# A change to a kernel

A Trainium2 kernel in raw Bass. Each change is traced through the code before it is run; then its result is given, and at the end why.

## The inputs

From the reference program:

~~~python
kernel_name = 'mk_seq_postln_d1_jaxref_r8_f2b1ae'
~~~

The reference program's inputs, by name, type and shape:

~~~text
L0_attn_hidden_states: float32 [2, 512, 512]
L0_attn_w_in: float32 [1284, 512]
L0_attn_conv_w: float32 [768, 4]
L0_attn_conv_b: float32 [768]
L0_attn_A_log: float32 [4]
L0_attn_D: float32 [4]
L0_attn_dt_bias: float32 [4]
L0_attn_w_out: float32 [512, 512]
L0_attn_ln1_w: float32 [512]
L0_attn_ln2_w: float32 [512]
L0_attn_gate_w: float32 [1792, 512]
L0_attn_up_w: float32 [1792, 512]
L0_attn_down_w: float32 [512, 1792]
L0_ffn_w_gate: float32 [1376, 512]
L0_ffn_w_up: float32 [1376, 512]
L0_ffn_w_down: float32 [512, 1376]
~~~

## The kernel

This version passes the check below. Parts that the changes do not touch are left out, as marked.

~~~python
from contextlib import ExitStack
import numpy as np
import concourse.bass as bass
from concourse import mybir
F32 = mybir.dt.float32
F32R = mybir.dt.float32r
BF16 = mybir.dt.bfloat16
FP8 = mybir.dt.float8e4
ALU = mybir.AluOpType
ACT = mybir.ActivationFunctionType
P = 128
NB, L, D = 2, 512, 512
KD = D // P
NC = L // P
NT = NB * NC
H = 4
NX = 2 + H
NZ = H
TAPS = 4
FM = 1792 // P
I = 1376
FF = -(-I // P)
NIN = (NX + NZ) // 2
EPS = 1e-5
RAW = 2 * KD * P
SCAN_ACT = 6
FILL = 8
NPRE = 11
def build_schedule():
    steps, loads = [], []
    def load(kind, *which):
        loads.append((kind, *which))
        return ("load", len(loads) - 1)
    def scan_parts(b):
        parts = []
        for r in range(NC + 2):
            state = [("state", b, r - 1)] if 1 <= r <= NC else []
            enter = [("chunk", b, r)] if r < NC else []
            norm = [("norm2", b, r - 2)] if r >= 2 else []
            decay = [("decay", b, r)] if r < NC else []
            if r + 1 < NC:
                decay.append(("until", b, r + 1))
            leave = [("outproj", b, r - 1)] if 1 <= r <= NC else []
            turn = [("turn2", b, r - 2)] if r >= 2 else []
            parts += [([], state + enter, norm), (decay, turn + leave, [])]
        return parts
    steps += [("norm1", t) for t in range(NC)]
    steps += [("turn1", 0), ("turn1", 1), ("prepare",), ("turn1", 2), ("turn1", 3), load("in", 0)]
    steps += [("norm1", 4), ("norm1", 5), ("dt", 0), load("in", 1), ("norm1", 6), ("norm1", 7)]
    steps.append(load("in", 2))
    parts = scan_parts(0)
    for j in range(NX + NZ):
        before, after, last = parts.pop(0) if j >= NX + NZ - 2 else ([], [], [])
        steps += before + [("inproj", 0, j)]
        if j in (0, 2):
            steps.append(load("in", 3 + j // 2))
        if j == 6:
            steps.append(("until", 0, 0))
        if 1 <= j <= NC:
            steps.append(("turn1", NC + j - 1))
        if 2 <= j < NX + 2:
            steps.append(("silu", 0, j - 2))
        if j in (5, 6):
            steps.append(load("out", j - 5))
        if j == NX + NZ - 2:
            steps.append(("dt", 1))
        if j == NX + NZ - 1:
            steps.append(("dtturn", 1))
        steps += after + [("conv", 0, j)] + last
        if j == 5:
            steps.append(("dtturn", 0))
    sums = [("sumgu", f) for f in range(FF)] + [("sumdn", p) for p in range(FF // 2 + 1)]
    later = scan_parts(1)
    for j in range(NX + NZ):
        before, after, last = parts.pop(0)
        if j >= NX + NZ - 2:
            early, middle, _ = later.pop(0)
            before, after = before + early, after + middle
        convolve = j < NX and j % 2 == 1
        steps += before + ([("conv", 1, j - 1)] if convolve else []) + [("inproj", 1, j)] + after
        steps += ([("conv", 1, j)] if convolve else []) + last
        if j in (2, 4, 6):
            steps += [("silu", 1, j - 2), ("silu", 1, j - 1)]
        if j in (0, 1, 2, 3, 5, 7):
            steps.append(load(*sums.pop(0)))
        if j >= NX + NZ - 2:
            steps.append(load("ga", j - (NX + NZ - 2)))
        if j == NX:
            steps.append(("until", 1, 0))
    assert not parts
    for s in range(NX + NZ):
        before, after, last = later.pop(0)
        first, second = [("p1", s)], [("p2", s - 1)] if s >= 1 else []
        turned = [c for kind, *_, c in after if kind == "turn2"]
        if s == NX + NZ - 1:
            steps += before + first + after + [("thigh", NC - 1), ("tlow", NC - 1)] + second + [("gsplit", 0)]
        elif s == SCAN_ACT:
            steps += before + second + after + first + last
        elif s == 0:
            steps += before + after + first + last
        elif turned and s < NX + NZ - 3:
            steps += before + first + [("turn2", 1, *turned), ("thigh", *turned)] + second
            steps += [step for step in after if step[0] != "turn2"] + [("tlow", *turned)] + last
        else:
            steps += before + first
            for step in after:
                steps.append(step)
                if step[0] == "turn2":
                    steps.append(("thigh", step[2]))
            steps += second + [("tlow", c) for c in turned] + last
        if s + 2 < NPRE:
            steps.append(load("ga", s + 2))
        if s in (0, 2, 4, 6):
            steps.append(load(*sums.pop(0)))
        if s == NX + NZ - 2:
            steps.append(load("gb", 0))
    steps += [("p1", NPRE - 1), ("p2", NPRE - 2), load("gb", 1), ("p2", NPRE - 1)]
    assert not later and NPRE == NX + NZ + 1
    tern = [("qgu", f) for f in range(FF)] + [("qdn", p) for p in range(FF // 2 + 1)]
    def ternary():
        which = tern.pop(0)
        halves = 1 if which == ("qdn", FF // 2) and FF % 2 else 2
        return [load(*which)], [("quant", which, i) for i in range(halves)]
    filler = {1: NPRE, 3: NPRE + 1, 5: NPRE + 2}
    halves = []
    for f in range(FM):
        steps.append(("p6", f))
        if f >= 1:
            steps += [("m1", f - 1), ("p4", f - 1)]
        if f + 1 < FM:
            steps.append(("gsplit", f + 1))
        if f + 2 < FM:
            steps.append(load("gb", f + 2))
        if f == FM - 1:
            steps.append(load("dn", 0))
        if f + 1 in filler:
            steps.append(load("ga", filler[f + 1]))
        steps.append(("p5", f))
        if f == FM - 1:
            steps += [("act", 0, 0), ("act", 0, 1)]
        if f in filler:
            steps.append(("p1", filler[f]))
        steps.append(("p7", f))
        if f < NPRE:
            steps.append(("silu0", f))
        steps.append(("p3", f))
        if f in filler:
            steps.append(("p2", filler[f]))
        if sums:
            steps.append(load(*sums.pop(0)))
        if f == 7:
            steps.append(("scales",))
        if f in (8, 10, 12):
            loads_now, halves = ternary()
            steps += loads_now
        if f >= 8:
            steps.append(halves.pop(0))
    steps += [("p4", FM - 1), load("dn", 1), ("m1", FM - 1)]
    for f in range(FM):
        if f % 2 == 0 and f // 2 + 2 < FM // 2:
            steps.append(load("dn", f // 2 + 2))
# ... lines 162 to 185 left out
    for b in range(NB):
        for f in range(FF):
# ... lines 188 to 193 left out
                steps.append(("qcvdn", dn_wide.pop(0)))
            if f >= 1:
                steps.append(("inter", b, f - 1))
            if tern and f in (2, 4):
                loads_now, halves = ternary()
                steps += loads_now
            if b == 0 and halves:
# ... lines 201 to 209 left out
SCHEDULE, LOADS = build_schedule()
RAW_SLOTS = 3
DN_EARLY = 9
GA_SLOTS = 3
A22_SLOTS = 3
ACT_SLOTS = 4
WARM_UP = 30
KEEP_WARM = {1: 11, 2: 8, 3: 9}
IN_ON_DVE = 2
INPROJ = [n for n, w in enumerate(LOADS) if w[0] == "in"]
SPLITS = [n for n, w in enumerate(LOADS) if w[0] == "out"]
PRODUCTS = [s for s in SCHEDULE if s[0] in ("p1", "p2", "p3", "p4", "p5", "p6", "p7")]
# ... lines 222 to 224 left out
        kind, at = s[0], s[1:]
# ... lines 226 to 231 left out
        elif kind in ("p6", "p3"):
# ... lines 233 to 239 left out
        elif kind in ("turn1", "ln1t", "scales", "dtturn"):
# ... lines 241 to 245 left out
        elif kind in ("outproj", "turn2", "ffndown"):
# ... lines 247 to 250 left out
JOBS_A, JOBS_B = psum_jobs()
JOB_A, JOB_B = {j: n for n, j in enumerate(JOBS_A)}, {j: n for n, j in enumerate(JOBS_B)}
BY_PRODUCTS = ("al", "p3", "p5", "p6", "p74")
DONE_A = [j for j in JOBS_A if j[0] not in BY_PRODUCTS]
DONE_B = [j for j in JOBS_B if j[0] not in BY_PRODUCTS]
def layer_kernel(nc, hidden, w_in, w_dt, conv_w, conv_b, a_log, d_skip, dt_bias, w_out, ln1_w, ln2_w,
                 w_gu, w_dn, f_gu, f_dn, out):
    with ExitStack() as ctx:
        def sb(name, shape, dt=F32, scope=ctx):
            return scope.enter_context(nc.sbuf_tensor(name, shape, dt))
        def sem(name):
            return ctx.enter_context(nc.semaphore(name))
        x = sb("x", [P, NT, D])
        xT_h = sb("xT_h", [P, KD, NB * L], F32R)
        xT_l = sb("xT_l", [P, KD, NB * L], F32R)
# ... lines 266 to 278 left out
        rstd = sb("rstd", [P, 4 * NT])
# ... lines 280 to 295 left out
        def overlay(*tiles):
            scope, end, made = ExitStack(), 0, []
            for name, offset, shape, dt in tiles:
                if offset > end:
                    sb(f"up_to_{name}", [P, (offset - end) // 4], F32, scope)
                made.append(sb(name, shape, dt, scope))
                end = offset + int(np.prod(shape[1:])) * {F32: 4, F32R: 4, BF16: 2, FP8: 1}[dt]
            scope.close()
            return made
# ... lines 305 to 317 left out
        xn, ln1_sb, wdt = overlay(("xn", 61440, [P, NT, D], F32), ("ln1_sb", 77824, [P, D], F32),
                                  ("wdt", 79872, [P, KD, P], F32R))
        tT_h, tT_l, alpha, act, beta, a22, wsum, u_t, v_t, c12, q8 = overlay(
            ("tT_h", 0, [P, 3, 2, L], F32R), ("tT_l", 12288, [P, 3, 2, L], F32R),
            ("alpha", 24576, [P, GA_SLOTS, 2, L], F32R), ("act", 36864, [P, FM, 2, L], F32),
            ("beta", 94208, [P, 2, 2, RAW], F32R), ("a22", 110592, [P, A22_SLOTS, 2, 2 * P], F32R),
            ("wsum", 116736, [P, 2, RAW], F32), ("u_t", 124928, [P, 2, L], F32), ("v_t", 129024, [P, L], F32),
            ("c12", 131072, [P, L], F32), ("q8", 133120, [P, FF, RAW], FP8))
# ... lines 326 to 333 left out
        psA = ctx.enter_context(nc.psum_tensor("psA", [P, 4, 512], F32))
        psB = ctx.enter_context(nc.psum_tensor("psB", [P, 4, 512], F32))
# ... lines 336 to 353 left out
        b_done = sem("b_done")
        a_free = [sem(f"a_free{i}") for i in range(4)]
        b_free = [sem(f"b_free{i}") for i in range(4)]
        sq_ready = sem("sq_ready")
        rstd_ready = sem("rstd_ready")
        nrm_ready = sem("nrm_ready")
        xTh_ready = sem("xTh_ready")
        aexp_ready = sem("aexp_ready")
        dte_in = sem("dte_in")
        dte_out = sem("dte_out")
# ... lines 364 to 407 left out
        dve_chain = sem("dve_chain")
        pool_chain = sem("pool_chain")
        def bank_a(job):
            return psA[:, JOB_A[job] % 4, :]
        def bank_b(job):
            return psB[:, JOB_B[job] % 4, :]
        def freed_a(job):
            return a_free[JOB_A[job] % 4], JOB_A[job] // 4 + 1
        def freed_b(job):
            return b_free[JOB_B[job] % 4], JOB_B[job] // 4 + 1
        def done_a(job):
            return a_done, DONE_A.index(job) + 1
        def done_b(job):
            return b_done, DONE_B.index(job) + 1
        def done_p(kind, f):
            return p_done, PRODUCTS.index((kind, f)) + 1
        def bank_of(job):
            return bank_a(job) if job in JOB_A else bank_b(job)
        def freed(job):
            return freed_a(job) if job in JOB_A else freed_b(job)
        def completed(job):
            return done_a(job) if job in JOB_A else done_b(job)
        def turned_b1(c):
            return bank_b(("turn2", 1, c)).rearrange("p (k q) -> p k q", k=KD)
        def heads(tile):
            return tile.rearrange("p (h q) -> p h q", h=H)
        def chunk(c):
            return slice(c * P, (c + 1) * P)
        def load_number(*load):
            return LOADS.index(load)
        def split_count(*load):
            return SPLITS.index(load_number(*load)) + 1
        def in_split(i):
            return (in_low_ready, i + 1) if i < IN_ON_DVE else (in_low_late, i + 1 - IN_ON_DVE)
        def dn_place(f):
            if f >= DN_EARLY:
                return dn_late, f - DN_EARLY
            return dn_early, (f + 6) % 8 if f < 8 else f
        def dn_tile(f):
            tile, slot = dn_place(f)
            return tile[:, slot, 0, :], tile[:, slot, 1, :]
        def dn_parts(p):
            (tile, slot), (other, _) = dn_place(2 * p), dn_place(2 * p + 1)
            if tile is other:
                return [(slice(0, RAW), tile[:, slot:slot + 2, 0, :], tile[:, slot:slot + 2, 1, :])]
            return [(slice(0, D), tile[:, slot:slot + 1, 0, :], tile[:, slot:slot + 1, 1, :]),
                    (slice(D, RAW), other[:, 0:1, 0, :], other[:, 0:1, 1, :])]
        def dn_place_free(p):
            if p == 0:
                return done_p("p2", FM - 1)
            if p == 1:
                return done_p("p5", FM - 1)
            return freed_a(("p74", FM - 1))
        def by_tile(columns):
            return columns.rearrange("p (t d) -> p t d", d=D)
        def raw_arrived(eng, n):
            eng.wait_ge(raw_loaded[n % RAW_SLOTS], 16 * (n // RAW_SLOTS + 1))
        def split_parts(n):
            kind, *at = LOADS[n]
            if kind == "in":
                return win_h[:, at[0], :], win_l[:, at[0], :]
            return wout_h[:, at[0], :], wout_l[:, at[0], :]
        def down_used(n):
            b, f = divmod(n, FM)
            if f == FM - 1:
                return completed(("down", b, NC - 1))
            return act_free, (FM - 1) * b + f + 1
        TERN = [n for n, w in enumerate(LOADS) if w[0] in ("qgu", "qdn")]
        SUMS = [n for n, w in enumerate(LOADS) if w[0] in ("sumgu", "sumdn")]
        TURNS = [s for s in SCHEDULE if s[0] in ("turn1", "ln1t") or s[:2] == ("turn2", 0)]
        NORMS = [s for s in SCHEDULE if s[0] in ("norm1", "outproj", "ln1", "ln2")]
        N_CONST = 16 * 6
        def norm_number(step):
            return NORMS.index(step)
        def tile_of(step):
            return step[1] if len(step) == 2 else NC * step[1] + step[2]
# ... lines 484 to 498 left out
        def sum_parts(n):
            return 2 if LOADS[n][0] == "sumgu" else down_width(LOADS[n][1]) // D
        def down_width(p):
            return RAW if 2 * p + 1 < FF else D
# ... lines 503 to 505 left out
            def load_x(t):
                sp.dma_start(x[:, t, :], hidden[t]).then_inc(x_loaded[t], 16)
# ... lines 508 to 536 left out
        def _(pool):
            chain = [0]
            def link(ins):
                chain[0] += 1
                ins.then_inc(pool_chain, 1)
                pool.wait_ge(pool_chain, chain[0])
            def reciprocal_deviation(step, mean_square, factor):
                i = norm_number(step)
                link(nc.gpsimd.tensor_scalar(var[:, i:i + 1], mean_square, factor, EPS, ALU.mult, ALU.add))
                nc.gpsimd.tensor_tensor(rstd[:, i:i + 1], var[:, i:i + 1], minus_half[:], ALU.pow)\
                    .then_inc(rstd_ready, 1)
# ... lines 548 to 561 left out
            def prepare():
                pool.wait_ge(consts_loaded, N_CONST)
                pool.wait_ge(wdt_ready, 2)
                nc.gpsimd.tensor_tensor(wdt[:, :, H:2 * H], wdt_raw[:], wdt[:, :, 0:H].bitcast(F32), ALU.subtract)\
                    .then_inc(wdt_ready, 1)
                nc.gpsimd.tensor_tensor(heads(diag_d[:]), ident[:].unsqueeze(1).to_broadcast([P, H, P]),
                                        dskip_sb[:].unsqueeze(2).to_broadcast([P, H, P]), ALU.mult)\
                    .then_inc(diag_ready, 1)
            def low_part_of_input(n):
                high, low = split_parts(n)
                pool.wait_ge(in_high_ready, INPROJ.index(n) + 1)
                raw_arrived(pool, n)
                nc.gpsimd.tensor_tensor(low, raw[:, n % RAW_SLOTS, :], high.bitcast(F32), ALU.subtract)\
                    .then_inc(in_low_late, 1)
            def weight_sums(n):
                f = LOADS[n][1]
                raw_arrived(pool, n)
                if f == 0:
                    pool.wait_ge(*done_b(("outproj", NB - 1, NC - 1)))
                a11, a12, a21, a22_raw = (raw[:, n % RAW_SLOTS, 2 * P * i:2 * P * (i + 1)] for i in range(4))
                s3, s4, s2, s1 = (wsum[:, f % 2, 2 * P * i:2 * P * (i + 1)] for i in range(4))
                link(nc.gpsimd.tensor_tensor(s1, a21, a22_raw, ALU.add))
                nc.gpsimd.tensor_tensor(s2, s1, a11, ALU.subtract).then_inc(wsum_ready, 1)
                nc.gpsimd.tensor_tensor(s3, a11, a21, ALU.subtract)
                pool.wait_ge(wsum_ready, 2 * f + 1)
                nc.gpsimd.tensor_tensor(s4, a12, s2, ALU.subtract).then_inc(wsum_ready, 1)
            def low_parts_of_sums(f):
                for i, cols in enumerate((slice(RAW // 2, RAW), slice(0, RAW // 2))):
                    pool.wait_ge(gb_high, 2 * f + i + 1)
                    nc.gpsimd.tensor_tensor(beta[:, f % 2, 1, cols], wsum[:, f % 2, cols],
                                            beta[:, f % 2, 0, cols].bitcast(F32), ALU.subtract).then_inc(gb_low, 1)
            def up_to_query(t):
                b, c = t // NC, t % NC
                pool.wait_ge(dt_ready, b + 1)
                if t >= 1:
                    last = ((t - 1) // NC, (t - 1) % NC)
                    pool.wait_ge(*done_b(("csb" if last[1] > 0 else "seg", *last)))
                for to, part in ((until_h, adt_h), (until_l, adt_l)):
                    nc.gpsimd.tensor_tensor(
                        heads(to[:]), tri[:].unsqueeze(1).to_broadcast([P, H, P]),
                        part[:, b, H * c:H * c + H].bitcast(F32).unsqueeze(2).to_broadcast([P, H, P]),
                        ALU.mult).then_inc(until_ready, 1)
                if t >= 1:
                    pool.wait_ge(dt_taken, t)
                nc.gpsimd.tensor_tensor(heads(dt_until[:]), tri[:].unsqueeze(1).to_broadcast([P, H, P]),
                                        dtT[:, b, H * c:H * c + H].unsqueeze(2).to_broadcast([P, H, P]), ALU.mult)\
                    .then_inc(dt_until_ready, 1)
            for step in SCHEDULE:
                kind, at = step[0], step[1:]
                if kind == "load" and LOADS[at[0]][0] == "out":
                    n = at[0]
                    high, low = split_parts(n)
                    pool.wait_ge(high_ready, SPLITS.index(n) + 1)
                    raw_arrived(pool, n)
                    nc.gpsimd.tensor_tensor(low, raw[:, n % RAW_SLOTS, :], high.bitcast(F32), ALU.subtract)\
# ... lines 617 to 621 left out
                elif kind == "norm1":
                    pool.wait_ge(sq_ready, at[0] + 1)
                    reciprocal_deviation(step, sq[:, at[0]:at[0] + 1], 1.0 / D)
                elif kind == "prepare":
                    prepare()
                elif kind == "load" and at[0] in INPROJ[IN_ON_DVE:]:
                    low_part_of_input(at[0])
                elif kind == "until":
                    up_to_query(tile_of(step))
                elif kind == "decay":
                    b, c = at
                    t = NC * b + c
                    if c < NC - 1:
                        i = (NC - 1) * b + c
                        pool.wait_ge(wend_ready, i + 1)
                        pool.wait_ge(*freed_b(("xb", b, c)))
                        if i >= 1:
                            before = (b, c - 1) if c else (b - 1, NC - 2)
                            pool.wait_ge(*done_b(("st", *before)))
                        nc.gpsimd.tensor_tensor(heads(xs[:]), xnbn[:, 0:P].unsqueeze(1).to_broadcast([P, H, P]),
                                                wend[:, t % 2, :].unsqueeze(2).to_broadcast([P, H, P]), ALU.mult)\
                            .then_inc(xs_ready, 1)
                    if c > 0:
                        i = (NC - 1) * b + c - 1
                        pool.wait_ge(*freed_b(("csb", b, c)))
                        pool.wait_ge(xbc_ready, NX * (b + 1))
                        nc.gpsimd.tensor_tensor(heads(ecs[:]), heads(ecs[:]), xbc[b][:, 2:NX, chunk(c)], ALU.mult)\
                            .then_inc(cs_scaled, 1)
                    pool.wait_ge(*freed_b(("cb", b, c)))
                    pool.wait_ge(diag_ready, 1)
                    nc.gpsimd.tensor_tensor(decay[:], decay[:], diag_d[:], ALU.add).then_inc(att_ready, 1)
                elif kind == "outproj":
                    t = tile_of(step)
                    i = NT + t
                    pool.wait_ge(sq_ready, i + 1)
                    reciprocal_deviation(step, sq[:, i:i + 1], 1.0 / D)
                    pool.wait_ge(*freed_b(step))
# ... lines 659 to 672 left out
        def _(s):
            def prepare():
                s.wait_ge(consts_loaded, N_CONST)
                s.wait_ge(wdt_ready, 1)
                nc.scalar.activation(wdt[:, :, 0:H], wdt_raw[:], ACT.Copy).then_inc(wdt_ready, 1)
                nc.scalar.activation(aneg[:], alog_sb[:], ACT.Exp).then_inc(aexp_ready, 1)
            sums = 0
            for step in SCHEDULE:
# ... lines 681 to 709 left out
                elif kind == "load" and LOADS[at[0]][0] == "ga":
# ... lines 711 to 715 left out
                    else:
                        s.wait_ge(*done_p("p2", f - GA_SLOTS))
                    nc.scalar.activation(alpha[:, f % GA_SLOTS, 0, :], raw[:, n % RAW_SLOTS, 0:KD * P], ACT.Copy)\
                        .then_inc(ga_high, 1)
                elif kind == "load" and LOADS[at[0]][0] == "gb":
# ... lines 721 to 723 left out
                    if f < A22_SLOTS:
                        s.wait_ge(*done_b(("outproj", NB - 1, NC - 1)))
                    else:
                        s.wait_ge(*done_p("p4", f - A22_SLOTS))
                    nc.scalar.activation(a22[:, f % A22_SLOTS, 0, :], raw[:, n % RAW_SLOTS, RAW - 2 * P:RAW], ACT.Copy)\
                        .then_inc(a22_high, 1)
# ... lines 730 to 741 left out
                        .then_inc(sq_ready, 1)
                elif kind == "prepare":
                    prepare()
                elif kind == "thigh":
                    c = at[0]
                    s.wait_ge(t_ready, 2 * c + 1)
                    nc.scalar.activation(tT_h[:, 0:2, :, chunk(c)], t_f[:, 0:2], ACT.Copy).then_inc(t_high, 1)
                    s.wait_ge(t_ready, 2 * c + 2)
                    nc.scalar.activation(xT_h[:, 0:2, chunk(NC + c)], t_f[:, 3], ACT.Copy)
                    nc.scalar.activation(xT_h[:, 2:4, chunk(NC + c)], turned_b1(c)[:, 2:4, :], ACT.Copy)
                    nc.scalar.activation(tT_h[:, 2, :, chunk(c)], t_f[:, 2], ACT.Copy).then_inc(t_high, 1)
                elif kind in ("turn1", "ln1t") or step[:2] == ("turn2", 0):
                    t = tile_of(step)
                    s.wait_ge(*done_b(step))
                    if kind == "turn2":
                        nc.scalar.activation(xT_f[:, :, chunk(t)], bank_b(step).rearrange("p (k q) -> p k q", k=KD),
                                             ACT.Copy)
                    nc.scalar.activation(xT_h[:, :, chunk(t)], bank_b(step).rearrange("p (k q) -> p k q", k=KD),
                                         ACT.Copy).then_inc(xTh_ready, 1)
                elif kind == "dt":
                    b = at[0]
                    s.wait_ge(*done_a(("dt", b)))
                    nc.scalar.activation(nrm[0:2 * H, b, :], bank_a(("dt", b))[0:2 * H, :], ACT.Copy)\
                        .then_inc(freed_a(("dt", b))[0], 1)
                elif kind == "dtturn":
                    b = at[0]
                    s.wait_ge(dte_in, b + 1)
                    nc.scalar.activation(dtw[:, 2, :], dtw[:, 1, :], ACT.Exp).then_inc(dte_out, 1)
                    s.wait_ge(dtl_in, b + 1)
                    nc.scalar.activation(dtw[:, 4, :], dtw[:, 3, :], ACT.Ln).then_inc(dtl_out, 1)
                elif kind == "inproj":
                    b, j = at
# ... lines 774 to 785 left out
                elif kind == "chunk":
                    b, c = at
                    t = NC * b + c
                    s.wait_ge(*done_b(("xb", b, c)))
                    if t >= 1:
                        s.wait_ge(*done_b(("y", (t - 1) // NC, (t - 1) % NC)))
                    nc.scalar.activation(xnbn[:], bank_b(("xb", b, c))[:, 0:2 * P], ACT.Copy)\
                        .then_inc(freed_b(("xb", b, c))[0], 1)
                    s.wait_ge(*done_b(("seg", b, c)))
                    nc.scalar.activation(decay[:], bank_b(("seg", b, c)), ACT.Exp)\
                        .then_inc(freed_b(("seg", b, c))[0], 1)
                    if c > 0:
                        job = ("csb", b, c)
                        s.wait_ge(*done_b(job))
                        nc.scalar.activation(gend[:, t % 2, :], heads(bank_b(job))[:, :, P - 1], ACT.Exp)\
                            .then_inc(gend_ready, 1)
# ... lines 802 to 856 left out
                elif kind == "ffn":
# ... lines 858 to 861 left out
                    if n >= 2:
                        s.wait_ge(*freed_a(("fu", (n - 2) // FF, (n - 2) % FF)))
                    nc.scalar.activation(gate_t[:, n % 2, :], bank_a(job), ACT.Copy).then_inc(freed_a(job)[0], 1)
                elif kind == "inter":
                    b, f = at
                    n = FF * b + f
                    s.wait_ge(*freed_a(("fu", b, f)))
                    nc.scalar.activation(int_h[:, f, :], prod_t[:, n % 2, :], ACT.Copy).then_inc(inth_ready, 1)
        @block.vector
        def _(v):
            chain = [0]
            def link(ins):
                chain[0] += 1
                ins.then_inc(dve_chain, 1)
                v.wait_ge(dve_chain, chain[0])
            def turned(step):
                n = TURNS.index(step)
                t = tile_of(step)
                v.wait_ge(xTh_ready, n + 1)
                nc.vector.tensor_tensor(xT_l[:, :, chunk(t)], bank_b(step).rearrange("p (k q) -> p k q", k=KD),
                                        xT_h[:, :, chunk(t)].bitcast(F32), ALU.subtract)\
                    .then_inc(freed_b(step)[0], 1)
            def statistics(t, i):
                link(nc.vector.bn_stats(bn6[:, i % 2, :], x[:, t, :]))
                nc.vector.bn_aggr(mv[:, i, :], bn6[:, i % 2, :]).then_inc(bn_ready, 1)
            for step in SCHEDULE:
                kind, at = step[0], step[1:]
                if kind == "norm1":
                    t = at[0]
                    v.wait_ge(rstd_ready, norm_number(step) + 1)
                    if t == 0:
                        v.wait_ge(ln1_loaded, 16)
                    v.wait_ge(x_loaded[t], 16)
                    nc.vector.scalar_tensor_tensor(out=xn[:, t, :], in0=x[:, t, :],
                                                   scalar=rstd[:, norm_number(step):norm_number(step) + 1],
                                                   in1=ln1_sb[:], op0=ALU.mult, op1=ALU.mult).then_inc(nrm_ready, 1)
                elif kind == "turn2" and at[0] == 1:
                    c = at[1]
                    b12, b22 = turned_b1(c)[:, 0:2, :], turned_b1(c)[:, 2:4, :]
                    v.wait_ge(*done_b(step))
                    link(nc.vector.tensor_tensor(t_f[:, 0], b12, xT_f[:, 0:2, chunk(c)], ALU.subtract))
                    nc.vector.tensor_tensor(t_f[:, 1], b22, t_f[:, 0], ALU.subtract).then_inc(t_ready, 1)
                    v.wait_ge(t_ready, 2 * c + 1)
                    nc.vector.tensor_tensor(t_f[:, 3], t_f[:, 1], xT_f[:, 0:2, chunk(c)], ALU.subtract)
                    nc.vector.tensor_tensor(t_f[:, 2], xT_f[:, 2:4, chunk(c)], t_f[:, 1], ALU.subtract)\
                        .then_inc(t_ready, 1)
                elif kind == "tlow":
                    c = at[0]
                    v.wait_ge(t_high, 2 * c + 1)
                    nc.vector.tensor_tensor(tT_l[:, 0:2, :, chunk(c)], t_f[:, 0:2],
                                            tT_h[:, 0:2, :, chunk(c)].bitcast(F32), ALU.subtract).then_inc(t_low, 1)
                    v.wait_ge(t_high, 2 * c + 2)
                    nc.vector.tensor_tensor(xT_l[:, 0:2, chunk(NC + c)], t_f[:, 3],
                                            xT_h[:, 0:2, chunk(NC + c)].bitcast(F32), ALU.subtract)
                    job = ("turn2", 1, c)
                    nc.vector.tensor_tensor(xT_l[:, 2:4, chunk(NC + c)], turned_b1(c)[:, 2:4, :],
                                            xT_h[:, 2:4, chunk(NC + c)].bitcast(F32), ALU.subtract)\
                        .then_inc(freed_b(job)[0], 1)
                    nc.vector.tensor_tensor(tT_l[:, 2, :, chunk(c)], t_f[:, 2],
                                            tT_h[:, 2, :, chunk(c)].bitcast(F32), ALU.subtract).then_inc(t_low, 1)
                elif kind == "load" and LOADS[at[0]][0] == "ga":
                    n = at[0]
# ... lines 924 to 946 left out
                elif kind == "dtturn":
                    b = at[0]
                    v.wait_ge(*done_b(step))
                    v.wait_ge(aexp_ready, 1)
                    by_chunk = "p (c h) -> p c h"
# ... lines 952 to 958 left out
                    v.wait_ge(*freed_b(step))
                    nc.vector.scalar_tensor_tensor(out=dtw[:, 1, :], in0=dtw[:, 0, :], scalar=-1.0, in1=dtw[:, 0, :],
                                                   op0=ALU.mult, op1=ALU.min).then_inc(dte_in, 1)
                    v.wait_ge(dte_out, b + 1)
                    nc.vector.tensor_scalar(dtw[:, 3, :], dtw[:, 2, :], 1.0, None, ALU.add).then_inc(dtl_in, 1)
                    v.wait_ge(dtl_in, b + 1)
                    link(nc.vector.scalar_tensor_tensor(out=dtw[:, 5, :], in0=dtw[:, 3, :], scalar=-1.0,
                                                        in1=dtw[:, 2, :], op0=ALU.add, op1=ALU.subtract))
                    link(nc.vector.tensor_scalar(dtw[:, 6, :], dtw[:, 3, :], -0.5, 1.5, ALU.mult, ALU.add))
                    link(nc.vector.tensor_tensor(dtw[:, 5, :], dtw[:, 5, :], dtw[:, 6, :], ALU.mult))
                    v.wait_ge(dtl_out, b + 1)
                    link(nc.vector.tensor_tensor(dtw[:, 7, :], dtw[:, 4, :], dtw[:, 5, :], ALU.subtract))
                    link(nc.vector.scalar_tensor_tensor(out=dtT[:, b, :], in0=dtw[:, 0, :], scalar=0.0,
                                                        in1=dtw[:, 7, :], op0=ALU.max, op1=ALU.add))
# ... lines 973 to 991 left out
                elif kind == "decay":
# ... lines 993 to 995 left out
                    v.wait_ge(dt_until_ready, t + 1)
                    nc.vector.tensor_tensor(decay[:], decay[:], dt_until[:], ALU.mult).then_inc(dt_taken, 1)
                    v.wait_ge(dt_taken, t + 1)
                    if c < NC - 1:
# ... lines 1000 to 1062 left out
                    nc.vector.tensor_tensor(v_t[:], bank_b(("p5", f)), u_t[:, f % 2, :], ALU.add).then_inc(v_ready, 1)
# ... lines 1064 to 1067 left out
                    nc.vector.tensor_tensor(bank_b(("p5", f)), bank_a(("p74", f)), v_t[:], ALU.add)\
# ... lines 1069 to 1078 left out
                    nc.vector.tensor_tensor(act[:, f, 1, :], bank_b(("p5", f)), c12[:], ALU.mult)\
# ... lines 1080 to 1179 left out
        def _(pe):
            def open_a(job):
                if JOB_A[job] >= 4:
                    pe.wait_ge(a_free[JOB_A[job] % 4], JOB_A[job] // 4)
                return bank_a(job)
            def open_b(job):
                if JOB_B[job] >= 4:
                    pe.wait_ge(b_free[JOB_B[job] % 4], JOB_B[job] // 4)
                return bank_b(job)
            def split_product(ps, parts, low_weights):
                for i, (sh, _, mh, ml) in enumerate(parts):
                    nc.tensor.matmul(ps, sh, mh, start=i == 0, stop=False)
                    nc.tensor.matmul(ps, sh, ml, start=False, stop=False)
                if low_weights:
                    pe.wait_ge(*low_weights)
                for i, (_, sl, mh, _) in enumerate(parts):
                    done = nc.tensor.matmul(ps, sl, mh, start=False, stop=i == len(parts) - 1)
                return done
            def product(ps, weights, moving, opens, low_weights):
# ... lines 1199 to 1208 left out
                nc.tensor.matmul(ps, weights[:, 1, chunk(1)], high[:, 1, :], start=False, stop=True,
                                 skip_group_check=not opens).then_inc(p_done, 1)
            def moving_x(b, k):
                return xT_h[:, k:k + 2, b * L:(b + 1) * L], xT_l[:, k:k + 2, b * L:(b + 1) * L]
            def moving_t(i):
                return tT_h[:, i], tT_l[:, i]
            def sum_weights(f, i):
                return beta[:, f % 2, :, 2 * P * i:2 * P * (i + 1)]
            def turn(step, tile):
                ps = open_b(step)
                for k in range(KD):
                    done = nc.tensor.transpose(ps[:, chunk(k)], tile[:, chunk(k)], ident[:])
                done.then_inc(b_done, 1)
            def seq(tile, k, b):
                return tile[:, k, b * L:(b + 1) * L]
            pe.wait_ge(consts_ready, 1)
            def keep_warm(n):
                for _ in range(n):
                    nc.tensor.transpose(psA[:, 3, 0:P], ident[:], ident[:])
            keep_warm(WARM_UP)
            for step in SCHEDULE:
                kind, at = step[0], step[1:]
                if kind == "turn1":
                    pe.wait_ge(nrm_ready, at[0] + 1)
                    turn(step, xn[:, at[0], :])
                    keep_warm(KEEP_WARM.get(at[0], 0))
                elif kind == "turn2":
                    t = tile_of(step)
                    pe.wait_ge(nrm_ready, NT + t + 1)
                    turn(step, nrm2)
                elif kind == "ln1t":
                    pe.wait_ge(ln1_ready, at[0] + 1)
                    turn(step, x[:, at[0], :])
                elif kind == "dt":
                    b = at[0]
                    pe.wait_ge(xTh_ready, TURNS.index(("turn1", NC * b + NC - 1)) + 1)
                    pe.wait_ge(wdt_ready, 3)
                    ps = open_a(("dt", b))
                    for k in range(KD):
                        nc.tensor.matmul(ps, wdt[:, k, :], seq(xT_h, k, b), start=k == 0, stop=False)
                    for c in range(NC):
                        pe.wait_ge(*freed_b(("turn1", NC * b + c)))
                    for k in range(KD):
                        done = nc.tensor.matmul(ps, wdt[:, k, :], seq(xT_l, k, b), start=False, stop=k == KD - 1)
                    done.then_inc(a_done, 1)
                elif kind == "dtturn":
                    b = at[0]
                    pe.wait_ge(*freed_a(("dt", b)))
                    ps = open_b(step)
                    for c in range(NC):
# ... lines 1259 to 1261 left out
                elif kind == "inproj":
                    b, j = at
                    for c in range(NC if j == 0 else 0):
                        pe.wait_ge(*freed_b(("turn1", NC * b + c)))
                    pe.wait_ge(in_high_ready, j // 2 + 1)
                    ps = open_a(("in", b, j))
# ... lines 1268 to 1396 left out
def _columns(w, per):
    n_out, n_in = w.shape
    a = w.reshape(n_out // (per * P), per * P, n_in // P, P)
    return np.ascontiguousarray(a.transpose(0, 3, 2, 1)).reshape(n_out // (per * P), P, -1)
def _gate_up(gate, up):
    return np.ascontiguousarray(np.concatenate([_columns(gate, 1), _columns(up, 1)], axis=2))
def _down(w):
    n_out, n_in = w.shape
    a = w.T.reshape(n_in // (2 * P), 2, P, n_out)
    return np.ascontiguousarray(a.transpose(0, 2, 1, 3)).reshape(n_in // (2 * P), P, 2 * n_out)
def kernel(**inputs):
# ... lines 1408 to 1413 left out
    def padded(w, axis, tiles):
        pad = [(0, 0), (0, 0)]
        pad[axis] = (0, tiles * P - w.shape[axis])
        return np.pad(w, pad)
# ... lines 1418 to 1436 left out
    args = [nc.dram_tensor(f"in_{k}", v.shape, mybir.dt.from_np(v.dtype), kind="ExternalInput").ap()
            for k, v in arrays.items()]
    out = nc.dram_tensor("out", (NT, P, D), F32, kind="ExternalOutput").ap()
# ... lines 1440 to 1443 left out
~~~

## The check

Each version is built for the chip and then run in the instruction-level simulator with its race detector on. The run must end, and the outputs must be finite and agree with the reference within bounds. A version can fail by a data race, a semaphore race, a deadlock, NaN or inf, wrong values, a read of memory that it has not written, or a refusal by the build. The simulator fills memory that was never written with NaN and refuses most reads of bytes that still belong to an earlier tile.

## Change 1, to the kernel above

~~~diff
--- before.py
+++ after.py
@@ -46,18 +46,25 @@
         return parts
     steps += [("norm1", t) for t in range(NC)]
     steps += [("turn1", 0), ("turn1", 1), ("prepare",), ("turn1", 2), ("turn1", 3), load("in", 0)]
-    steps += [("norm1", 4), ("norm1", 5), ("dt", 0), load("in", 1), ("norm1", 6), ("norm1", 7)]
-    steps.append(load("in", 2))
+    steps += [("dt", 0), load("in", 1), load("in", 2)]
     parts = scan_parts(0)
     for j in range(NX + NZ):
         before, after, last = parts.pop(0) if j >= NX + NZ - 2 else ([], [], [])
         steps += before + [("inproj", 0, j)]
+        if j < 3:
+            steps.append((("dtturn", "dtlog", "dtend")[j], 0))
+        if j == 0:
+            steps += [("norm1", 4), ("norm1", 5)]
+        if j == 1:
+            steps += [("norm1", 6), ("norm1", 7)]
         if j in (0, 2):
             steps.append(load("in", 3 + j // 2))
-        if j == 6:
+        if 1 <= j <= NC:
+            steps.append(("scale1", NC + j - 1))
+        if j == 5:
             steps.append(("until", 0, 0))
-        if 1 <= j <= NC:
-            steps.append(("turn1", NC + j - 1))
+        if 3 <= j < NC + 3:
+            steps.append(("turn1", NC + j - 3))
         if 2 <= j < NX + 2:
             steps.append(("silu", 0, j - 2))
         if j in (5, 6):
@@ -65,10 +72,8 @@
         if j == NX + NZ - 2:
             steps.append(("dt", 1))
         if j == NX + NZ - 1:
-            steps.append(("dtturn", 1))
+            steps += [("dtturn", 1), ("dtlog", 1)]
         steps += after + [("conv", 0, j)] + last
-        if j == 5:
-            steps.append(("dtturn", 0))
     sums = [("sumgu", f) for f in range(FF)] + [("sumdn", p) for p in range(FF // 2 + 1)]
     later = scan_parts(1)
     for j in range(NX + NZ):
@@ -78,43 +83,48 @@
             before, after = before + early, after + middle
         convolve = j < NX and j % 2 == 1
         steps += before + ([("conv", 1, j - 1)] if convolve else []) + [("inproj", 1, j)] + after
+        if j == 0:
+            steps.append(("dtend", 1))
         steps += ([("conv", 1, j)] if convolve else []) + last
         if j in (2, 4, 6):
             steps += [("silu", 1, j - 2), ("silu", 1, j - 1)]
         if j in (0, 1, 2, 3, 5, 7):
             steps.append(load(*sums.pop(0)))
-        if j >= NX + NZ - 2:
-            steps.append(load("ga", j - (NX + NZ - 2)))
+        if j == NX + NZ - 1:
+            steps += [load("ga", 0), load("ga", 1)]
         if j == NX:
             steps.append(("until", 1, 0))
     assert not parts
+    later_work = []
     for s in range(NX + NZ):
         before, after, last = later.pop(0)
         first, second = [("p1", s)], [("p2", s - 1)] if s >= 1 else []
+        alpha = [load("ga", s + 2)] if s + 2 < NPRE else []
+        if s in (0, 2, 4, 6):
+            alpha.append(load(*sums.pop(0)))
         turned = [c for kind, *_, c in after if kind == "turn2"]
         if s == NX + NZ - 1:
-            steps += before + first + after + [("thigh", NC - 1), ("tlow", NC - 1)] + second + [("gsplit", 0)]
-        elif s == SCAN_ACT:
-            steps += before + second + after + first + last
-        elif s == 0:
-            steps += before + after + first + last
-        elif turned and s < NX + NZ - 3:
-            steps += before + first + [("turn2", 1, *turned), ("thigh", *turned)] + second
-            steps += [step for step in after if step[0] != "turn2"] + [("tlow", *turned)] + last
+            steps += before + first + after + [("thigh", NC - 1), ("tbank", NC - 1), ("tlow", NC - 1)] + second
+            assert not later_work
+        elif s % 2 == 0:
+            if s == 0:
+                steps += after + later_work + first
+            elif s == SCAN_ACT:
+                steps += second + after + later_work + first
+            else:
+                steps += first + after + later_work + second
+            steps += last + alpha
+            later_work = []
         else:
+            assert not before or before[0][0] == "decay"
             steps += before + first
-            for step in after:
-                steps.append(step)
-                if step[0] == "turn2":
-                    steps.append(("thigh", step[2]))
-            steps += second + [("tlow", c) for c in turned] + last
-        if s + 2 < NPRE:
-            steps.append(load("ga", s + 2))
-        if s in (0, 2, 4, 6):
-            steps.append(load(*sums.pop(0)))
+            for c in turned:
+                steps += [("turn2", 1, c), ("thigh", c), ("tbank", c)]
+            steps += second + [step for step in after if step[0] != "turn2"] + last
+            later_work = [("tlow", c) for c in turned] + alpha
         if s == NX + NZ - 2:
             steps.append(load("gb", 0))
-    steps += [("p1", NPRE - 1), ("p2", NPRE - 2), load("gb", 1), ("p2", NPRE - 1)]
+    steps += [("p1", NPRE - 1), ("gsplit", 0), ("p2", NPRE - 2), load("gb", 1), ("p2", NPRE - 1)]
     assert not later and NPRE == NX + NZ + 1
     tern = [("qgu", f) for f in range(FF)] + [("qdn", p) for p in range(FF // 2 + 1)]
     def ternary():
@@ -129,33 +139,35 @@
             steps += [("m1", f - 1), ("p4", f - 1)]
         if f + 1 < FM:
             steps.append(("gsplit", f + 1))
+        steps.append(("p5", f))
         if f + 2 < FM:
             steps.append(load("gb", f + 2))
-        if f == FM - 1:
-            steps.append(load("dn", 0))
-        if f + 1 in filler:
-            steps.append(load("ga", filler[f + 1]))
-        steps.append(("p5", f))
-        if f == FM - 1:
-            steps += [("act", 0, 0), ("act", 0, 1)]
         if f in filler:
             steps.append(("p1", filler[f]))
         steps.append(("p7", f))
         if f < NPRE:
             steps.append(("silu0", f))
+        if f == FM - 1:
+            steps.append(("act", 0, 0))
         steps.append(("p3", f))
+        if f == FM - 2:
+            steps.append(load("dn", 0))
+        if f == FM - 1:
+            steps.append(("act", 0, 1))
+        if f + 1 in filler:
+            steps.append(load("ga", filler[f + 1]))
         if f in filler:
             steps.append(("p2", filler[f]))
         if sums:
             steps.append(load(*sums.pop(0)))
         if f == 7:
             steps.append(("scales",))
-        if f in (8, 10, 12):
+        if f in (8, 10):
             loads_now, halves = ternary()
             steps += loads_now
-        if f >= 8:
+        if 8 <= f < 12:
             steps.append(halves.pop(0))
-    steps += [("p4", FM - 1), load("dn", 1), ("m1", FM - 1)]
+    steps += [("m1", FM - 1), ("p4", FM - 1), load("dn", 1)]
     for f in range(FM):
         if f % 2 == 0 and f // 2 + 2 < FM // 2:
             steps.append(load("dn", f // 2 + 2))
@@ -194,7 +206,7 @@
                 steps.append(("qcvdn", dn_wide.pop(0)))
             if f >= 1:
                 steps.append(("inter", b, f - 1))
-            if tern and f in (2, 4):
+            if tern and f in (0, 2, 4):
                 loads_now, halves = ternary()
                 steps += loads_now
             if b == 0 and halves:
@@ -357,6 +369,9 @@
         sq_ready = sem("sq_ready")
         rstd_ready = sem("rstd_ready")
         nrm_ready = sem("nrm_ready")
+        scaled = sem("scaled")
+        scaled_nrm = sem("scaled_nrm")
+        t_bank = sem("t_bank")
         xTh_ready = sem("xTh_ready")
         aexp_ready = sem("aexp_ready")
         dte_in = sem("dte_in")
@@ -622,6 +637,10 @@
                 elif kind == "norm1":
                     pool.wait_ge(sq_ready, at[0] + 1)
                     reciprocal_deviation(step, sq[:, at[0]:at[0] + 1], 1.0 / D)
+                elif kind == "scale1":
+                    t = at[0]
+                    pool.wait_ge(scaled, t - NC + 1)
+                    nc.gpsimd.tensor_tensor(xn[:, t, :], xn[:, t, :], ln1_sb[:], ALU.mult).then_inc(scaled_nrm, 1)
                 elif kind == "prepare":
                     prepare()
                 elif kind == "load" and at[0] in INPROJ[IN_ON_DVE:]:
@@ -742,13 +761,19 @@
                         .then_inc(sq_ready, 1)
                 elif kind == "prepare":
                     prepare()
+                elif kind == "scale1":
+                    t = at[0]
+                    i = norm_number(("norm1", t))
+                    s.wait_ge(rstd_ready, i + 1)
+                    nc.scalar.activation(xn[:, t, :], x[:, t, :], ACT.Copy, scale=rstd[:, i:i + 1]).then_inc(scaled, 1)
                 elif kind == "thigh":
                     c = at[0]
                     s.wait_ge(t_ready, 2 * c + 1)
+                    nc.scalar.activation(xT_h[:, 2:4, chunk(NC + c)], turned_b1(c)[:, 2:4, :], ACT.Copy)\
+                        .then_inc(t_bank, 1)
                     nc.scalar.activation(tT_h[:, 0:2, :, chunk(c)], t_f[:, 0:2], ACT.Copy).then_inc(t_high, 1)
                     s.wait_ge(t_ready, 2 * c + 2)
                     nc.scalar.activation(xT_h[:, 0:2, chunk(NC + c)], t_f[:, 3], ACT.Copy)
-                    nc.scalar.activation(xT_h[:, 2:4, chunk(NC + c)], turned_b1(c)[:, 2:4, :], ACT.Copy)
                     nc.scalar.activation(tT_h[:, 2, :, chunk(c)], t_f[:, 2], ACT.Copy).then_inc(t_high, 1)
                 elif kind in ("turn1", "ln1t") or step[:2] == ("turn2", 0):
                     t = tile_of(step)
@@ -767,6 +792,8 @@
                     b = at[0]
                     s.wait_ge(dte_in, b + 1)
                     nc.scalar.activation(dtw[:, 2, :], dtw[:, 1, :], ACT.Exp).then_inc(dte_out, 1)
+                elif kind == "dtlog":
+                    b = at[0]
                     s.wait_ge(dtl_in, b + 1)
                     nc.scalar.activation(dtw[:, 4, :], dtw[:, 3, :], ACT.Ln).then_inc(dtl_out, 1)
                 elif kind == "inproj":
@@ -888,6 +915,8 @@
                 kind, at = step[0], step[1:]
                 if kind == "norm1":
                     t = at[0]
+                    if t >= NC:
+                        continue
                     v.wait_ge(rstd_ready, norm_number(step) + 1)
                     if t == 0:
                         v.wait_ge(ln1_loaded, 16)
@@ -905,6 +934,13 @@
                     nc.vector.tensor_tensor(t_f[:, 3], t_f[:, 1], xT_f[:, 0:2, chunk(c)], ALU.subtract)
                     nc.vector.tensor_tensor(t_f[:, 2], xT_f[:, 2:4, chunk(c)], t_f[:, 1], ALU.subtract)\
                         .then_inc(t_ready, 1)
+                elif kind == "tbank":
+                    c = at[0]
+                    job = ("turn2", 1, c)
+                    v.wait_ge(t_bank, c + 1)
+                    nc.vector.tensor_tensor(xT_l[:, 2:4, chunk(NC + c)], turned_b1(c)[:, 2:4, :],
+                                            xT_h[:, 2:4, chunk(NC + c)].bitcast(F32), ALU.subtract)\
+                        .then_inc(freed_b(job)[0], 1)
                 elif kind == "tlow":
                     c = at[0]
                     v.wait_ge(t_high, 2 * c + 1)
@@ -913,10 +949,6 @@
                     v.wait_ge(t_high, 2 * c + 2)
                     nc.vector.tensor_tensor(xT_l[:, 0:2, chunk(NC + c)], t_f[:, 3],
                                             xT_h[:, 0:2, chunk(NC + c)].bitcast(F32), ALU.subtract)
-                    job = ("turn2", 1, c)
-                    nc.vector.tensor_tensor(xT_l[:, 2:4, chunk(NC + c)], turned_b1(c)[:, 2:4, :],
-                                            xT_h[:, 2:4, chunk(NC + c)].bitcast(F32), ALU.subtract)\
-                        .then_inc(freed_b(job)[0], 1)
                     nc.vector.tensor_tensor(tT_l[:, 2, :, chunk(c)], t_f[:, 2],
                                             tT_h[:, 2, :, chunk(c)].bitcast(F32), ALU.subtract).then_inc(t_low, 1)
                 elif kind == "load" and LOADS[at[0]][0] == "ga":
@@ -959,6 +991,8 @@
                     v.wait_ge(*freed_b(step))
                     nc.vector.scalar_tensor_tensor(out=dtw[:, 1, :], in0=dtw[:, 0, :], scalar=-1.0, in1=dtw[:, 0, :],
                                                    op0=ALU.mult, op1=ALU.min).then_inc(dte_in, 1)
+                elif kind == "dtlog":
+                    b = at[0]
                     v.wait_ge(dte_out, b + 1)
                     nc.vector.tensor_scalar(dtw[:, 3, :], dtw[:, 2, :], 1.0, None, ALU.add).then_inc(dtl_in, 1)
                     v.wait_ge(dtl_in, b + 1)
@@ -966,6 +1000,10 @@
                                                         in1=dtw[:, 2, :], op0=ALU.add, op1=ALU.subtract))
                     link(nc.vector.tensor_scalar(dtw[:, 6, :], dtw[:, 3, :], -0.5, 1.5, ALU.mult, ALU.add))
                     link(nc.vector.tensor_tensor(dtw[:, 5, :], dtw[:, 5, :], dtw[:, 6, :], ALU.mult))
+                elif kind == "dtend":
+                    b = at[0]
+                    by_chunk = "p (c h) -> p c h"
+                    chunks_heads = [P, NC, H]
                     v.wait_ge(dtl_out, b + 1)
                     link(nc.vector.tensor_tensor(dtw[:, 7, :], dtw[:, 4, :], dtw[:, 5, :], ALU.subtract))
                     link(nc.vector.scalar_tensor_tensor(out=dtT[:, b, :], in0=dtw[:, 0, :], scalar=0.0,
@@ -1229,12 +1267,15 @@
             for step in SCHEDULE:
                 kind, at = step[0], step[1:]
                 if kind == "turn1":
-                    pe.wait_ge(nrm_ready, at[0] + 1)
+                    if at[0] < NC:
+                        pe.wait_ge(nrm_ready, at[0] + 1)
+                    else:
+                        pe.wait_ge(scaled_nrm, at[0] - NC + 1)
                     turn(step, xn[:, at[0], :])
                     keep_warm(KEEP_WARM.get(at[0], 0))
                 elif kind == "turn2":
                     t = tile_of(step)
-                    pe.wait_ge(nrm_ready, NT + t + 1)
+                    pe.wait_ge(nrm_ready, NC + t + 1)
                     turn(step, nrm2)
                 elif kind == "ln1t":
                     pe.wait_ge(ln1_ready, at[0] + 1)
~~~

### Trace

**1. Hunks in order.**
- Prologue and batch 0 `inproj` loop: `norm1` 4–7 and `dtturn` 0 move; `scale1`, `dtlog`, `dtend` are new; `turn1` 4–7 go from j=1–4 to j=3–6; `until` 0,0 from j=6 to j=5.
- End of that loop, batch 1 loop: `dtlog` 1, `dtend` 1; `ga` 0 and 1 both at j=9.
- Scan loop over s: reordered, with `later_work` and `tbank`; `gsplit` 0 later.
- FM loop: `p5`, `dn` 0, `act`, `ga` and ternaries move; the tail is `m1`, `p4`, `dn` 1.
- `ffn` loop: ternaries at f=0, 2, 4.
- New semaphores `scaled`, `scaled_nrm`, `t_bank`.
- Pool and ScalarE `scale1` (xn, rstd, ln1_sb); ScalarE `thigh` order; `dtlog`.
- VectorE: `norm1` skips t≥4; `tbank`; `tlow` loses the bank read; dt split in three.
- PE: `turn1` waits `scaled_nrm` for t≥4; `turn2` waits `nrm_ready` at `NC + t + 1`.

**2. scale1: is ln1_sb loaded when Pool reads it?** Pool has no printed wait on `ln1_loaded`; only VectorE has, at t=0. The chain is indirect. Pool waits `scaled` ≥ 1. ScalarE raises it at j=1, after its `turn1` 0 step, which waits `done_b`. PE raised that after `nrm_ready` ≥ 1, and VectorE raised that after `v.wait_ge(ln1_loaded, 16)`. The read is therefore ordered.

**3. scale1: xn, rstd, x.** For t=4, `norm_number` is 4 and ScalarE waits `rstd_ready` 5, raised by Pool's fifth `norm1`. For t=7 it waits 8. Pool then waits `scaled` 1 to 4 and multiplies xn in place over identical elements; PE waits `scaled_nrm` 1 to 4. All increments of each come from one engine in order. ScalarE's square, in a block partly left out, already needs x[t]; its result gates rstd through `sq_ready`. A `[P,1]` fp32 scale pointer on an ACTIVATE is a form the Trainium skill describes, and Pool touches only SBUF.

**4. nrm_ready count.** VectorE now raises it for t=0..3 only, so 4. Output tile t then gives 4+t+1, matching `NC + t + 1`: t=0 waits 5, t=7 waits 12. An old `NT` left here would have hung; no printed wait keeps it. The increment for `norm2` is left out.

**5. Could the late turn1 jam?** Printed B jobs run turn1 0–3, dtturn 0, turn1 4–7, so turn1 4 is job 5 in bank 1 and waits for turn1 1 to be freed, long past. At j=3 PE needs `scaled_nrm` 1. Pool reaches scale1 4 at j=1, after `norm1` 4–7 and input load 3. ScalarE squares 4 and 5 at j=0, 6 and 7 at j=1, both before its own scale1 4. No engine waits for a later item. `dt` 1 at j=8 follows turn1 7 at j=6.

**6. The dt split.** Batch 0: dtturn at j=0 (`dte_in`, Exp, `dte_out`), dtlog at j=1 (`dtl_in`, Ln), dtend at j=2 (`dtl_out`, dtT). Every wait on one engine refers to an earlier step of the other, or to the same step where the other engine's raise needs only earlier values. `until` 0,0 at j=5 waits `dt_ready` 1. Batch 1: dtturn and dtlog at j=9, dtend at (1,0), `until` 1,0 at j=6. dtw is single, but batch 1 first writes it long after dtend 0 on the same engine; slot 1's old ScalarE read is covered by `dte_out`, and slots 2, 3 and 4 by `dtl_out`. The variables the split-off tail uses visibly are redefined in `dtend`.

**7. Scan loop: does dropping `before` lose a step?** `scan_parts(1)` has 12 entries, two of which are popped earlier, so even s holds entries `([], state + enter, norm)`. Nothing is lost at s=0, 2, 4, 6, 8. Odd s: s=1 has decay 1 and until 2; s=3 turn2 0 and outproj 1; s=7 turn2 2 and outproj 3; s=9 turn2 3. Each turn2 and outproj appears once. `later_work` of s=7 is emitted at s=8 and reset, so the assert at s=9 holds.

**8. ga order and slots.** `load()` numbers at construction. At s=1 ga 3 is numbered, then ga 4 and a sum at s=2; they are emitted as ga 3 inside s=2, then ga 4 and the sum, in the same order. ga 3 waits p2 0, issued at s=1. ga 6, at the end of s=4, waits p2 3, issued in s=4. ga 9, in s=8, waits p2 6 from s=7. ga 10 waits p2 7. Each p1 s finds ga s emitted earlier: ga 3 at s=2, ga 10 at s=8.

**9. thigh, tbank, tlow.** For c=0: VectorE writes t_f[0] and t_f[1] and raises `t_ready` 1; ScalarE then reads the bank and raises `t_bank` 1; VectorE `tbank` waits 1, reads and frees. Do the two engines meet in the bank? VectorE's t_f[3] and t_f[2] read SBUF only in between, so no collision arises. The free follows both readers: ScalarE through `t_bank`, VectorE's b12 and b22 through `link` and `t_ready`.

t_f is single. tlow c now sits one trip later, at s=4, 6, 8, still before turn2 c+1 at s=5, 7, 9; its wait `t_high` 2c+2 covers ScalarE's reads. tbank c precedes tlow c, so the last `t_low` increment still covers xT_l[2:4]. The bank's free no longer covers xT_l[0:2]; the batch 1 product waits are among the lines left out.

**10. FM loop.** gb f+2 waits p4 f−1, which precedes it in trip f. wsum slot f%2 is reused after `low_parts_of_sums(f)`, earlier on Pool. ga 11, 12, 13 come at f=0, 2, 4 and wait p2 8, 9, 10, already issued; their p1 comes at f=1, 3, 5. dn 0 at f=12 waits p2 13, issued at f=5. dn 1 waits p5 13, which is in the loop. The tail `m1`, `p4` matches the order inside the loop.

**11. Ternaries.** There are 17 loads. The loop drops from 3 to 2, with pops at f=8..11 consuming 4 halves exactly. The ffn loop gains f=0. The total is preserved if the omitted middle part is unchanged. Whether halves remain when f=0 overwrites the list depends on lines left out.

**12. Weighing.** No printed line yields a cycle, an uncovered read or a bad count. The riskiest new access is Pool's read of `ln1_sb`, closed by ScalarE's `turn1` wait on `done_b` before its first `scaled`. Residual risk lies in the omitted product waits and the `halves` handover. The forecast is a pass.

Verdict before the run: it passes the check (chance of passing: 77 in 100).

### Result

The version passed the check.

## Why change 1 passed

A near version failed with a data race:

~~~text
PsumBankConflict: PSUM bank conflict (core 0): DVE READ(psB) and the earlier Activation READ(psB) both use PSUM bank 4, partitions 0-31, and nothing orders them: the earlier instruction is Activation instruction #138 and engine DVE is only synchronized with Activation instructions through #134.
Prior Instruction I-1050 : ACT Activation wait:S[b_done]>=57 out=[dt.float32r@xT_h_set+2560:[[4096, 128], [1024, 2], [1, 128]]] in=[dt.float32@psB_set+256:[[2048, 128], [1, 256]], 0, 1, 0] func=ActivationFunctionType.Copy  update:S[t_bank]++1
[cut]
~~~

From that version to this one:

~~~diff
--- before.py
+++ after.py
@@ -769,8 +769,7 @@
                 elif kind == "thigh":
                     c = at[0]
-                    s.wait_ge(*done_b(("turn2", 1, c)))
+                    s.wait_ge(t_ready, 2 * c + 1)
                     nc.scalar.activation(xT_h[:, 2:4, chunk(NC + c)], turned_b1(c)[:, 2:4, :], ACT.Copy)\
                         .then_inc(t_bank, 1)
-                    s.wait_ge(t_ready, 2 * c + 1)
                     nc.scalar.activation(tT_h[:, 0:2, :, chunk(c)], t_f[:, 0:2], ACT.Copy).then_inc(t_high, 1)
                     s.wait_ge(t_ready, 2 * c + 2)
~~~

The place that could most easily break is the new ScalarE read of the turned bank in `thigh`. `turned_b1(c)[:, 2:4, :]` now goes before the `tT_h` copy, close to VectorE's own two reads of that bank, `b12` and `b22`.

The line that keeps it right is `s.wait_ge(t_ready, 2 * c + 1)`, placed ahead of the copy. VectorE's `b12` subtraction is closed by `link`. The `b22` subtraction raises `t_ready` to 2c+1. ScalarE therefore starts its read only after both VectorE reads have completed. VectorE's third read, in `tbank`, waits `v.wait_ge(t_bank, c + 1)`, which that copy raises. Between these reads VectorE's `t_f[:, 3]` and `t_f[:, 2]` touch SBUF only.

The near version waited only on `done_b` there, the same event that lets VectorE start, so both engines could read the bank together. Its message names the Activation copy from `psB_set+256` that updates `t_bank`, against a DVE read of bank 4. The DVE instruction is not named in the part printed; it is likely the `b12` or `b22` read. The rule comes from the message, and the Trainium skill's PSUM page agrees: ScalarE and VectorE reads of one bank and quadrant collide.

The trace in hindsight. The forecast was right. Step 9 decided it: it puts ScalarE's bank read after `t_ready` 1, finds only SBUF reads in between, and orders the freeing through `t_bank`. Step 12 ranks the `ln1_sb` read as riskiest; the near run shows that the bank read in `thigh` needed its ordering line. One clause of step 6 is false: ScalarE's rewrites of dtw slots 2 and 4 are ordered behind VectorE's old reads by `link` with its waits on `dte_in` and `dtl_in`, not by `dtl_out`, which covers slot 3 only; the ordering it claims still holds.

Steps 3, 4, 9, 10 and 11 touch left-out lines: the square, the `norm2` increment, the batch 1 product waits, the `gsplit` dispatch and the `halves` handover. The pass settles those doubts for the simulator only; a chip run is not run.

To carry over. When a PSUM read is moved earlier on ScalarE, check that a semaphore orders it against every VectorE read of the same bank, not only after the matmul or transpose that filled it.
